# Down projection of the expert FFN: the 64-row tail of the hidden dimension, its weight loads, gating, hi/lo split and matmuls

A Trainium2 kernel in raw Bass, reviewed for correctness before it was run.

## The reference

~~~python
import numpy as np
import jax
import jax.numpy as jnp
def _softmax(x, axis=-1):
    return jax.nn.softmax(x, axis=axis)
def _gelu(x):
    return jax.nn.gelu(x, approximate=True)
def _silu(x):
    return jax.nn.silu(x)
def _sigmoid(x):
    return jax.nn.sigmoid(x)
def _layernorm(x, axis=-1, eps=1e-05):
    m = jnp.mean(x, axis=axis, keepdims=True)
    v = jnp.var(x, axis=axis, keepdims=True)
    return (x - m) / jnp.sqrt(v + eps)
def _scatter_add(tgt, idx, src, axis=0):
    return tgt.at[idx].add(src)
def _segment_sum(src, seg, n):
    return jax.ops.segment_sum(src, seg, n)
kernel_name = 'mk_prb_d1_jaxref_r8_678f8f'
def setup_inputs(seed: int=0):
    np.random.seed(seed)
    _w = jnp.asarray
    def _L0_attn_setup():
        import jax, jax.numpy as jnp
        import numpy as np
        B, T, H = (4, 512, 256)
        G_EPS = 0.5
        LN_EPS = 1e-05
        INIT_STD = 0.02
        def _g_log(x):
            return jnp.where(x >= 0, jnp.log(jax.nn.relu(x) + G_EPS), -jax.nn.softplus(-x))
        key = jax.random.key(seed)
        ks = jax.random.split(key, 4)
        return {'hidden_states': jax.random.normal(ks[0], (B, T, H), jnp.float32), 'W_z': jax.random.normal(ks[1], (H, H), jnp.float32) * INIT_STD, 'b_z': jnp.zeros((H,), jnp.float32), 'W_h': jax.random.normal(ks[2], (H, H), jnp.float32) * INIT_STD, 'b_h': jnp.zeros((H,), jnp.float32), 'ln_w': jnp.ones((H,), jnp.float32), 'ln_b': jnp.zeros((H,), jnp.float32), 'h0': jax.random.normal(ks[3], (H,), jnp.float32) * INIT_STD}
    _L0_attn_in = _L0_attn_setup()
    def _L0_ffn_setup():
        import jax, jax.numpy as jnp
        import numpy as np
        NUM_EXPERTS = 8
        TOP_K = 2
        HIDDEN = 256
        FFN = 704
        BATCH, SEQ = (2, 128)
        key = jax.random.key(seed)
        ks = jax.random.split(key, 5)
        scale = 0.02
        hidden_states = jax.random.normal(ks[0], (BATCH, SEQ, HIDDEN), dtype=jnp.float32)
        w_gate = jax.random.normal(ks[1], (NUM_EXPERTS, HIDDEN), dtype=jnp.float32) * scale
        w1 = jax.random.normal(ks[2], (NUM_EXPERTS, FFN, HIDDEN), dtype=jnp.float32) * scale
        w2 = jax.random.normal(ks[3], (NUM_EXPERTS, HIDDEN, FFN), dtype=jnp.float32) * scale
        w3 = jax.random.normal(ks[4], (NUM_EXPERTS, FFN, HIDDEN), dtype=jnp.float32) * scale
        return {'hidden_states': hidden_states, 'w_gate': w_gate, 'w1': w1, 'w2': w2, 'w3': w3}
    _L0_ffn_in = _L0_ffn_setup()
    _d = {'L0_attn_hidden_states': _L0_attn_in['hidden_states'], 'L0_attn_W_z': _L0_attn_in['W_z'], 'L0_attn_b_z': _L0_attn_in['b_z'], 'L0_attn_W_h': _L0_attn_in['W_h'], 'L0_attn_b_h': _L0_attn_in['b_h'], 'L0_attn_ln_w': _L0_attn_in['ln_w'], 'L0_attn_ln_b': _L0_attn_in['ln_b'], 'L0_attn_h0': _L0_attn_in['h0'], 'L0_ffn_w_gate': _L0_ffn_in['w_gate'], 'L0_ffn_w1': _L0_ffn_in['w1'], 'L0_ffn_w2': _L0_ffn_in['w2'], 'L0_ffn_w3': _L0_ffn_in['w3']}
    _x0 = _d['L0_attn_hidden_states']
    _d['L0_attn_hidden_states'] = jax.random.normal(jax.random.fold_in(jax.random.key(seed), 1), (2, 1024, 256), dtype=_x0.dtype)
    del _x0
    return _d
def reference(L0_attn_hidden_states, L0_attn_W_z, L0_attn_b_z, L0_attn_W_h, L0_attn_b_h, L0_attn_ln_w, L0_attn_ln_b, L0_attn_h0, L0_ffn_w_gate, L0_ffn_w1, L0_ffn_w2, L0_ffn_w3):
    def _L0_attn_ref(hidden_states, W_z, b_z, W_h, b_h, ln_w, ln_b, h0):
        import jax, jax.numpy as jnp
        import numpy as np
        B, T, H = (4, 512, 256)
        G_EPS = 0.5
        LN_EPS = 1e-05
        INIT_STD = 0.02
        def _g_log(x):
            return jnp.where(x >= 0, jnp.log(jax.nn.relu(x) + G_EPS), -jax.nn.softplus(-x))
        Bc, Tc, Hc = hidden_states.shape
        k = hidden_states @ W_z.T + b_z
        log_z = -jax.nn.softplus(-k)
        log_coeffs = -jax.nn.softplus(k)
        log_tilde_h = _g_log(hidden_states @ W_h.T + b_h)
        log_h0 = jnp.broadcast_to(_g_log(h0), (Bc, 1, Hc))
        log_values = jnp.concatenate([log_h0, log_z + log_tilde_h], axis=1)
        a_star = jnp.pad(jnp.cumsum(log_coeffs, axis=-1), ((0, 0), (1, 0), (0, 0)))
        log_h = a_star + jax.lax.cumlogsumexp(log_values - a_star, axis=1)
        log_h = (log_h - log_h.mean()) / jnp.std(log_h, ddof=1)
        h = jnp.exp(log_h)[:, 1:, :]
        x = h + hidden_states
        mu = x.mean(axis=-1, keepdims=True)
        var = x.var(axis=-1, keepdims=True)
        return (x - mu) * jax.lax.rsqrt(var + LN_EPS) * ln_w + ln_b
    def _L0_ffn_ref(hidden_states, w_gate, w1, w2, w3):
        import jax, jax.numpy as jnp
        import numpy as np
        NUM_EXPERTS = 8
        TOP_K = 2
        HIDDEN = 256
        FFN = 704
        BATCH, SEQ = (2, 128)
        B, S, D = hidden_states.shape
        x = hidden_states.reshape(-1, D)
        router_logits = x @ w_gate.T
        routing_weights = jax.nn.softmax(router_logits.astype(jnp.float32), axis=-1)
        routing_weights, selected_experts = jax.lax.top_k(routing_weights, TOP_K)
        routing_weights = routing_weights / jnp.sum(routing_weights, axis=-1, keepdims=True)
        routing_weights = routing_weights.astype(x.dtype)
        out = jnp.zeros_like(x)
        for e in range(NUM_EXPERTS):
            expert_weight = jnp.sum(routing_weights * (selected_experts == e), axis=-1, keepdims=True)
            h = jax.nn.silu(x @ w1[e].T) * (x @ w3[e].T)
            out = out + h @ w2[e].T * expert_weight
        return out.reshape(B, S, D)
    x = L0_attn_hidden_states
    xn = _layernorm(x, axis=-1)
    x = x + _L0_attn_ref(xn, L0_attn_W_z, L0_attn_b_z, L0_attn_W_h, L0_attn_b_h, L0_attn_ln_w, L0_attn_ln_b, L0_attn_h0) + _L0_ffn_ref(xn, L0_ffn_w_gate, L0_ffn_w1, L0_ffn_w2, L0_ffn_w3)
    return x
_drawn_inputs = setup_inputs
def setup_inputs(seed=0):
    import zlib
    import numpy as np
    out = dict(_drawn_inputs(seed))
    spreads = {'L0_attn_b_z': (0.0, 1.18),
     'L0_attn_b_h': (0.0, 0.939),
     'L0_attn_ln_w': (1.0, 0.2),
     'L0_attn_ln_b': (0.0, 0.389)}
    factors = {'L0_attn_h0': 64.0,
     'L0_ffn_w_gate': 6.286,
     'L0_ffn_w1': 5.52,
     'L0_ffn_w2': 5.451,
     'L0_ffn_w3': 5.452,
     'L0_attn_W_h': 6.592}
    for name, (base, spread) in spreads.items():
        noise = np.random.default_rng([zlib.crc32(name.encode()), seed]).standard_normal(out[name].shape)
        drawn = base * np.exp(spread * noise) if base else spread * noise
        out[name] = jnp.asarray(drawn.astype(out[name].dtype))
    for name, factor in factors.items():
        out[name] = (out[name] * factor).astype(out[name].dtype)
    return out
~~~

## The kernel before

This version passed the check below.

Parts that the change does not touch are left out, as marked.

~~~python
import concourse.bass as bass
from concourse import mybir
from contextlib import ExitStack
P = 128
B, T, D = 2, 1024, 256
NTOK = B * T
NT = NTOK // P
Q = D // P
E, F = 8, 704
NTILES = (2 * NTOK + E * (P - 1)) // P
ORDER = (0, 2, 1, 3)
AT = (0, 0, 1, 2)
DEEP = 4
NCOL = -(-NTILES // DEEP) * DEEP + DEEP
LOOP = 4
SURE = 2 * NTOK // P + 1
FULL = F // P
HC = FULL + 1
TAIL = F - FULL * P
W13 = Q * 2 * F
WMAIN = W13 + FULL * D
WALL = WMAIN + D
LOADS = 5 * 16
PARTS_OF_H = 4
PIECES = 4
WP = WALL // PIECES
SMALL = [("wg", Q * E), ("bias", 2 * Q), ("h0", Q), ("wzh", Q * 2 * D), ("ln", 2 * D)]
FIRST = Q * E + 3 * Q
CH = 512
NCH = NTOK // CH
LN_EPS = 1e-5
NSTAT = B * (T + 1) * D
XD = D + 2
PARTS = [(0, 256), (256, 512), (512, F)]
SPLIT = 512
WARM = 96
FILL = 8
LAST_FILL = 12
BIG = 3.0e38
def build_program(nc, x, small, w_main, w_tail, out, xn_dram):
    fp32, f32r, i32 = mybir.dt.float32, mybir.dt.float32r, mybir.dt.int32
    u32, bf16 = mybir.dt.uint32, mybir.dt.bfloat16
    ALU, ACT, AX = mybir.AluOpType, mybir.ActivationFunctionType, mybir.AxisListType
    ds = bass.ds
    ctx = ExitStack()
    with ctx:
        def sb(name, shape, dt=fp32):
            return ctx.enter_context(nc.sbuf_tensor(name, shape, dt))
        def sem(name):
            return ctx.enter_context(nc.semaphore(name))
# ... lines 51 to 54 left out
        M = xnT_M[:, :].rearrange("p (g t) -> p g t", g=4)
        U = sb("U", [P, 2 * NTOK])
        Ug = U[:, :].rearrange("p (g t) -> p g t", g=4)
        A = sb("A", [P, 2 * NTOK])
        Ag = A[:, :].rearrange("p (g t) -> p g t", g=4)
        wbuf = sb("wbuf", [P, 2, 2, WALL], f32r)
        wflat = wbuf[:, :, :, :].rearrange("p s h n -> p (s h n)")
        raw = sb("raw", [P, WALL])
        tmp = sb("tmp", [P, 6, Q * CH])
        tflat = tmp[:, :, :].rearrange("p a n -> p (a n)")
        def grid(v):
            return v.rearrange("p (q n) -> p q n", q=Q)
        def chunk_of(v, c):
            return grid(v[:, :])[:, :, c * CH:(c + 1) * CH]
        nns = [grid(tmp[:, 2 + c, :]) for c in range(NCH)]
        l2s = [grid(tmp[:, c, :]) for c in range(2)] + nns[2:]
        g_h = tflat[:, 0:F]
        sl = tflat[:, F:2 * F]
        Dg = tmp[:, 2:6, :]
        hst = sb("hst", [P, 4 * P])
        eps = sb("eps", [P, 1])
        hT = sb("hT", [P, 2, HC * P], f32r)
        xT = sb("xT", [P, 2, 2, D], f32r)
        onehot_tile = hT[:, :, :].rearrange("p a n -> p (a n)")[:, 0:2 * NT * NCOL]
        onehot_pos = xT[:, :, :, :].rearrange("p a b n -> p a (b n)")
        work = sb("work", [P, DEEP * (XD + D)])
        xg = work[:, 0:DEEP * XD].rearrange("p (k d) -> p k d", d=XD)
        ysb = work[:, DEEP * XD:DEEP * (XD + D)].rearrange("p (k d) -> p k d", d=D)
        small_sb = sb("small_sb", [P, sum(n for _, n in SMALL)])
        where, start = {}, 0
        for name, n in SMALL:
            where[name] = small_sb[:, start:start + n]
            start += n
# ... lines 88 to 93 left out
        nmean = sb("nmean", [P, NT])
        ident = sb("ident", [P, P])
        tri = sb("tri", [P, P])
        ones = sb("ones", [P, P])
# ... lines 98 to 139 left out
        ht_at = [0]
        def pt(cols):
            ht_at[0] += cols
            return hflat[:, ht_at[0] - cols:ht_at[0]]
        cmp8 = pt(NCOL * E)
        ntile, tend, tstart, last = (pt(E) for _ in range(4))
        when = pt(3 * (E - 1))
        due = wflat[:, 2 * WALL:2 * WALL + NCOL * 3 * (E - 1)]
        plan_f, eid_f = pt(NCOL + 1), pt(NCOL)
        PS = ctx.enter_context(nc.psum_tensor("PS", [P, 8 * 512], fp32))
        up_wide = PS[:, 0:2 * 512].rearrange("p (n m c) -> p n m c", n=2, m=2)
        w1_ps = [up_wide[:, :, 0, :], PS[:, 2 * 512:2 * 512 + F - SPLIT]]
        w3_ps = [up_wide[:, :, 1, :], PS[:, 2 * 512 + F - SPLIT:2 * 512 + 2 * (F - SPLIT)]]
        sls = [sl[:, 0:SPLIT].rearrange("p (n c) -> p n c", n=2), sl[:, SPLIT:F]]
        g_hs = [g_h[:, 0:SPLIT].rearrange("p (n c) -> p n c", n=2), g_h[:, SPLIT:F]]
        hT_ps = PS[:, 3 * 512:3 * 512 + HC * P]
        xT_ps = PS[:, 5 * 512:5 * 512 + D].rearrange("p (q n) -> p q n", q=Q)
        y_ps = PS[:, 6 * 512:6 * 512 + D]
        stat_ps = PS[:, 7 * 512:7 * 512 + 4]
        tr_ps = PS[:, 7 * 512:8 * 512]
        cumh_ps = PS[:, 7 * 512:8 * 512]
        xT0_ps, xT1_ps = (PS[:, b * 512:b * 512 + D].rearrange("p (q n) -> p q n", q=Q) for b in (7, 6))
        k_ps = PS[:, 0:2 * CH]
        yh_ps = PS[:, 2 * CH:4 * CH]
        cum_ps = PS[:, 4 * CH:6 * CH]
        rank_ps = PS[:, 6 * 512:6 * 512 + NT * E]
        tot_ps = PS[:, 6 * 512 + 128:6 * 512 + 128 + NT * E]
        table_ps = PS[:, 6 * 512 + 256:6 * 512 + 256 + NCOL]
        logit_ps = PS[:, 7 * 512:7 * 512 + NT * E]
        warm_ps = PS[:, 7 * 512 + 256:7 * 512 + 256 + P]
        s_x = [sem(f"x_loaded{g}") for g in range(8)]
        s_small = sem("small_inputs_loaded")
        s_large = sem("projections_loaded")
        s_raw = sem("expert_loaded")
        s_const = sem("constants_made")
        s_pool = sem("pool_steps")
        s_dve = sem("dve_steps")
# ... lines 177 to 227 left out
        s_silu = sem("silu_ready")
        s_g = sem("gated_ready")
        s_ht = sem("gated_transposed")
        s_hhi = sem("h_hi_ready")
        s_hlo = sem("h_lo_ready")
        s_dn = sem("down_done")
        s_y = sem("y_copied")
# ... lines 235 to 271 left out
                    eng.nop(nofuse=True)
            nest(SURE)
            if end:
                end(used)
        def wslot(e, part, a):
            return wflat[:, ds(e % 2 * (2 * WALL) + (a + part * WALL), WP)]
        @block.sync
        def _(sp):
            for g in range(0, 8, 2):
                sp.dma_start(xn[:, 2 * g:2 * g + 2, :],
                             x[256 * g:256 * (g + 1), :].rearrange("(t p) d -> p t d", p=P)).then_inc(s_x[g], 16)
            sp.wait_ge(s_x[6], 16)
            for q in range(PIECES - 1):
                sp.dma_start(raw[:, q * WP:(q + 1) * WP], w_main[0][:, q * WP:(q + 1) * WP]).then_inc(s_raw, 16)
            sp.dma_start(raw[:, WP * (PIECES - 1):WMAIN], w_main[0][:, WP * (PIECES - 1):WMAIN]).then_inc(s_raw, 16)
            sp.dma_start(raw[P - TAIL:P, WMAIN:WALL], w_tail[0]).then_inc(s_raw, 16)
            sp.dma_start(out[0:NTOK, :].rearrange("(a r) d -> a (r d)", a=P),
                         x.rearrange("(a r) d -> a (r d)", a=P)).then_inc(s_fill, 16)
            sp.wait_ge(s_xn, NT - 4)
            sp.wait_ge(s_xo, 4)
            sp.wait_ge(s_rw, 1)
            for g in range(4):
                sp.dma_start(xn_dram[512 * g:512 * (g + 1), :].rearrange("(t p) d -> p t d", p=P),
                             xrow[:, 4 * g:4 * g + 4, :]).then_inc(s_xnd, 16)
            with sp.Fori(1, E) as e:
                def row(w, a, b):
                    return w[ds(e, 1)][:, :, a:b].rearrange("a p n -> (a p) n")
                for q in range(PIECES):
                    sp.wait_ge(s_w, PIECES * e - (PIECES - 1) + q)
                    sp.dma_start(raw[:, q * WP:min((q + 1) * WP, WMAIN)],
                                 row(w_main, q * WP, min((q + 1) * WP, WMAIN))).then_inc(s_raw, 16)
                sp.dma_start(raw[P - TAIL:P, WMAIN:WALL], row(w_tail, 0, D)).then_inc(s_raw, 16)
        @block.gpsimd
        def _(pool):
            n = [0]
            def step(ins):
                n[0] += 1
                ins.then_inc(s_pool, 1)
                pool.wait_ge(s_pool, n[0])
            pool.memset(ident[:, :], 0.0).then_inc(s_const, 1)
            pool.memset(ones[:, :], 1.0).then_inc(s_const, 1)
            pool.memset(tri[:, :], 1.0).then_inc(s_const, 1)
            pool.memset(ones_b[:, :], 1.0).then_inc(s_const, 1)
            pool.memset(tri_b[:, :], 1.0).then_inc(s_const, 1)
            pool.memset(raw[0:P - TAIL, WMAIN:WALL], 0.0).then_inc(s_const, 1)
            pool.wait_ge(s_const, 6)
            pool.affine_select(out=ident[:, :], in_=ident[:, :], compare_op=ALU.not_equal, fill=1.0, base=0,
                               pattern=[[-1, P]], channel_multiplier=1).then_inc(s_const, 1)
            pool.affine_select(out=tri[:, :], in_=tri[:, :], compare_op=ALU.is_gt, fill=0.0, base=0,
                               pattern=[[1, P]], channel_multiplier=-1).then_inc(s_const, 1)
            pool.affine_select(out=tri_b[:, :], in_=tri_b[:, :], compare_op=ALU.is_gt, fill=0.0, base=0,
                               pattern=[[1, P]], channel_multiplier=-1).then_inc(s_const, 1)
            pool.iota(iota_c[:, :], [[1, P]], base=0, channel_multiplier=0,
                      allow_small_or_imprecise_dtypes=True).then_inc(s_const, 1)
            pool.iota(id_f.rearrange("p (k t) -> p k t", k=2), [[NTOK, 2], [P, NT]], base=1, channel_multiplier=1,
                      allow_small_or_imprecise_dtypes=True).then_inc(s_const, 1)
            pool.iota(pad_row, [[0, NCOL]], base=NTOK + 1, channel_multiplier=1,
                      allow_small_or_imprecise_dtypes=True).then_inc(s_const, 1)
            pool.memset(eps[:, :], LN_EPS).then_inc(s_const, 1)
            pool.wait_ge(s_const, 13)
            for g in range(4):
                pool.wait_ge(s_mr, g + 1)
                for t in (4 * g, 4 * g + 2, 4 * g + 3):
                    pool.tensor_scalar(xn[:, t, :], xn[:, t, :], rstd[:, t:t + 1], nmean[:, t:t + 1],
                                       ALU.mult, ALU.add).then_inc(s_xn, 1)
            pool.wait_ge(s_xnd, 64)
            pool.wait_ge(s_gix, 1)
            def gather(j):
                if j >= DEEP:
                    pool.wait_ge(s_xt, j - DEEP + 1)
                    pool.wait_ge(s_ws, j - DEEP + 1)
                k = j % DEEP
                pool.indirect_dma_start(xg[:, k, :], None, xn_dram,
                                        bass.IndirectOffsetOnAxis(gidx[:, j:j + 1], 0)).then_inc(s_gt[k], 16)
            def rows_added(j, parts):
# ... lines 347 to 362 left out
            def split_due(before, j):
                done = pool.value_load(plan[0:1, ds(j + 1, 1)], min_val=0, max_val=PIECES * (E - 1))
                with pool.If(before < done):
                    with pool.Fori(before, done) as p:
                        part = pool.snap(p % PIECES * WP)
                        hold(pool, s_hi, p + (PIECES + 1))
                        lo, hi = (wslot(p // PIECES + 1, n, part) for n in (1, 0))
                        pool.tensor_tensor(lo, raw[:, ds(part, WP)], hi.bitcast(fp32), ALU.subtract).then_inc(s_w, 1)
                return done
            for j in range(DEEP + 1):
# ... lines 373 to 403 left out
                whole = pool.value_load(tiles_whole[0:1, 0:1], min_val=SURE - 1, max_val=NTILES - 1)
                hold(pool, s_st, whole * 16)
                hold(pool, s_y, used + 1)
                pool.indirect_dma_start(out, bass.IndirectOffsetOnAxis(scol[:, 0:1], 0),
                                        hst[:, 0:D], None, compute_op=ALU.add).then_inc(s_st, 16)
                hold(pool, s_st, 16 * used)
            tail(pool, tile, end, drain)
        @block.scalar
        def _(act):
            for g in range(1, 8, 2):
                if g == 5:
                    act.dma_start(small_sb[:, 0:FIRST], small[:, 0:FIRST]).then_inc(s_small, 16)
                act.dma_start(xn[:, 2 * g:2 * g + 2, :],
                              x[256 * g:256 * (g + 1), :].rearrange("(t p) d -> p t d", p=P)).then_inc(s_x[g], 16)
            act.dma_start(small_sb[:, FIRST:], small[:, FIRST:]).then_inc(s_large, 16)
            act.wait_ge(s_const, 13)
            act.preload_act_table_set("sqrt_and_others")
            e_steps = [0]
            def chain(ins):
                e_steps[0] += 1
                ins.then_inc(s_e, 1)
                act.wait_ge(s_e, e_steps[0])
            def deviations(g):
                act.wait_ge(s_var0, g + 1)
                act.activation(std[:, 4 * g:4 * g + 4], mv[:, 4 * g:4 * g + 4, 1], ACT.Sqrt,
                               bias=eps[:, :]).then_inc(s_std0, 1)
            def normal(g):
                act.wait_ge(s_mr, g + 1)
                t = 4 * g + 1
                act.activation(xn[:, t, :], xn[:, t, :], ACT.Identity, scale=rstd[:, t:t + 1],
                               bias=nmean[:, t:t + 1]).then_inc(s_xo, 1)
            def evacuate(m):
                act.wait_ge(s_xtr, m + 1)
                act.activation(xnT[:, :, 2 * P * m:2 * P * (m + 1)].rearrange("p q (t n) -> p t q n", t=2),
                               PS[:, (4 + m % 2) * 512:(5 + m % 2) * 512].rearrange("p (t q n) -> p t q n", t=2, q=Q),
                               ACT.Copy).then_inc(s_xnT, 1)
            def k_part(c):
# ... lines 441 to 510 left out
            def h_hi(j):
                act.wait_ge(s_ht, j + 1)
                act.wait_ge(s_dn, j + 0)
                act.activation(hT[:, 0, :], hT_ps, ACT.Copy).then_inc(s_hhi, 1)
            def silu(j):
                for n in range(2):
                    act.wait_ge(s_up, 2 * j + (n + 1))
                    act.activation(sls[n], w1_ps[n], ACT.Silu).then_inc(s_silu, 1)
            def split_due(before, j):
                done = act.value_load(plan[0:1, ds(j + 1, 1)], min_val=0, max_val=PIECES * (E - 1))
                with act.If(before < done):
                    with act.Fori(before, done) as p:
                        part = act.snap(p % PIECES * WP)
                        hold(act, s_raw, p // PIECES * LOADS + 2 * LOADS)
                        act.activation(wslot(p // PIECES + 1, 0, part), raw[:, ds(part, WP)], ACT.Copy).then_inc(s_hi, 1)
                return done
            act.wait_ge(s_uc[0], 2)
# ... lines 528 to 530 left out
            act.wait_ge(s_ht, 1)
            act.activation(hT[:, 0, :], hT_ps, ACT.Copy).then_inc(s_hhi, 1)
            split_due(0, 0)
            def y_copy(j):
                act.wait_ge(s_dn, j + 1)
                act.wait_ge(s_ws, j + 1)
                if j >= DEEP:
                    act.wait_ge(s_st, 16 * (j - DEEP + 1))
                act.activation(ysb[:, j % DEEP, :], y_ps, ACT.Copy, scale=wrow[:, j:j + 1]).then_inc(s_y, 1)
            def decay(r):
                act.wait_ge(s_D, r + 1)
# ... lines 542 to 624 left out
            def last_copy(used):
# ... lines 626 to 628 left out
                hold(act, s_dn, used)
                act.activation(hst[:, 0:D], y_ps, ACT.Copy, scale=wrow[:, NCOL:NCOL + 1]).then_inc(s_y, 1)
            tail(act, tile, last_copy)
        @block.vector
        def _(dve):
# ... lines 634 to 642 left out
            def scales(g):
# ... lines 644 to 646 left out
                dve.scalar_tensor_tensor(nmean[:, group], mv[:, group, 0], -1.0, rstd[:, group], ALU.mult,
                                         ALU.mult).then_inc(s_mr, 1)
            for g in range(4):
                dve.wait_ge(s_x[2 * g], 16)
# ... lines 651 to 663 left out
            dve.wait_ge(s_small, 16)
            dve.tensor_scalar(u0t[:, 0, :], h0_sb, 0.0, None, ALU.min).then_inc(s_u0i, 1)
            dve.tensor_scalar(u0t[:, 1, :], h0_sb, 0.0, None, ALU.max).then_inc(s_u0i, 1)
            dve.tensor_scalar(nbias[:, :], bias_sb[:, 1, :], -1.0, None, ALU.mult).then_inc(s_nb, 1)
            dve.wait_ge(s_raw, LOADS)
            for q in range(PIECES):
                dve.tensor_copy(wbuf[:, 0, 0, q * WP:(q + 1) * WP], raw[:, q * WP:(q + 1) * WP]).then_inc(s_hi, 1)
            for q in range(PIECES):
                dve.wait_ge(s_hi, q + 1)
                hi, lo = (wbuf[:, 0, n, q * WP:(q + 1) * WP] for n in range(2))
                dve.tensor_tensor(lo, raw[:, q * WP:(q + 1) * WP], hi.bitcast(fp32), ALU.subtract).then_inc(s_w, 1)
            dve.wait_ge(s_lg, 1)
            def te(v):
# ... lines 677 to 682 left out
            for k, (mx, src) in enumerate(((m1, logit), (m2, t_b))):
                idx = idx8[:, k * NT:(k + 1) * NT]
                step(dve.tensor_reduce(mx, te(src), AX.X, ALU.max))
                if k:
                    dve.tensor_tensor(w12[:, 0, :], m2, m1, ALU.subtract).then_inc(s_zin, 1)
                step(dve.tensor_tensor(te(t_a), te(src), over_e(mx), ALU.is_equal))
                step(dve.scalar_tensor_tensor(te(t_a), ramp, float(P), te(t_a), ALU.subtract, ALU.mult))
# ... lines 690 to 697 left out
            step(dve.reciprocal(xrow[:, :, D], w12[:, 0, :]))
            dve.tensor_tensor(xrow[:, :, D + 1], w12[:, 1, :], xrow[:, :, D], ALU.mult).then_inc(s_rw, 1)
            dve.wait_ge(s_rank, 1)
            et = "p (e t) -> p e t"
# ... lines 702 to 726 left out
            step(dve.tensor_tensor(oh, oh.bitcast(fp32), id_f.rearrange("p (s a) -> p s a", a=1)
                                   .to_broadcast([P, 2 * NT, NCOL]), ALU.mult))
            cols = iota_c[:, 0:NCOL].rearrange("p (c a) -> p c a", a=1)
            n_at = len(AT) - 1
            def tile_experts():
# ... lines 732 to 734 left out
                step(dve.tensor_reduce(eid_f, c8, AX.X, ALU.add))
                step(dve.tensor_scalar(eid_f, eid_f, float(E - 1), None, ALU.min))
                step(dve.tensor_copy(eid[:, :], eid_f))
                step(dve.tensor_scalar(last, tend, -1.0, None, ALU.add))
# ... lines 739 to 747 left out
                step(dve.tensor_tensor(when3, when3, last[:, 0:E - 1].rearrange("p (a e) -> p a e", a=1)
                                       .to_broadcast([P, n_at, E - 1]), ALU.min))
            def tile_plan():
                was = due.rearrange("p (c w) -> p c w", c=NCOL)
# ... lines 752 to 767 left out
            step(dve.tensor_copy(dtab, table_ps))
            step(dve.scalar_tensor_tensor(dpad, dtab, 0.0, pad_row, ALU.is_equal, ALU.mult))
            step(dve.tensor_scalar(dtab, dtab, -1.0, None, ALU.add))
            step(dve.tensor_scalar(dtok, dtab, float(NTOK), float(-NTOK), ALU.is_ge, ALU.mult))
            step(dve.tensor_tensor(dtok, dtok, dtab, ALU.add))
            dve.tensor_scalar(gidx[:, :], dtok, 0.0, None, ALU.max).then_inc(s_gix, 1)
# ... lines 774 to 796 left out
            def less_n(c):
                dve.wait_ge(s_yr, 4 * c + 4)
                u_wait(c)
                u_step(c, dve.tensor_tensor(chunk_of(U, c), chunk_of(U, c), nns[c], ALU.subtract))
            def less_l2(c):
                dve.wait_ge(s_l2, c + 1)
                u_wait(c)
                u_step(c, dve.tensor_tensor(chunk_of(U, c), chunk_of(U, c), l2s[c], ALU.subtract))
            def add_cumsum(c):
                dve.wait_ge(s_cum, c + 1)
# ... lines 807 to 809 left out
                a_step(c, ins)
                dve.wait_ge(s_ac[c], 1)
                dve.sem_inc(s_E, 1)
            def add_half(c, q):
                n = 2 * (c - 2) + (1 - q)
                dve.wait_ge(s_cumh, n + 1)
                u_wait(c)
                u_step(c, dve.tensor_tensor(chunk_of(U, c)[:, q, :], chunk_of(U, c)[:, q, :], cumh_ps, ALU.add))
                a_step(c, dve.tensor_tensor(chunk_of(A, c)[:, q, :], chunk_of(A, c)[:, q, :], cumh_ps, ALU.add))
            def x_lo(j, slot, src=xT_ps):
                dve.wait_ge(s_xhi, j + 1)
                hi, lo = (xT[:, slot, n, :].rearrange("p (q n) -> p q n", q=Q) for n in range(2))
                dve.tensor_tensor(lo, src, hi.bitcast(fp32), ALU.subtract).then_inc(s_xlo, 1)
            def h_lo(j):
                dve.wait_ge(s_hhi, j + 1)
                dve.tensor_tensor(hT[:, 1, :], hT_ps, hT[:, 0, :].bitcast(fp32), ALU.subtract).then_inc(s_hlo, 1)
            def gate(j):
                for n in range(2):
                    dve.wait_ge(s_silu, 2 * j + (n + 1))
                    dve.tensor_tensor(g_hs[n], sls[n], w3_ps[n], ALU.mult).then_inc(s_g, 1)
            def run_max(r):
                g = ORDER[r]
                for c in (2 * (g % 2), 2 * (g % 2) + 1):
                    dve.wait_ge(s_uc[c], u_steps[c])
                dve.tensor_tensor_scan(M[:, g, :], Ug[:, g, :], Ug[:, g, :], u0[:, g:g + 1],
                                       ALU.max, ALU.max).then_inc(s_M, 1)
            def max_steps(r):
                g = ORDER[r]
                dve.wait_ge(s_M, r + 1)
                dve.tensor_tensor(Dg[:, r, 0:1], u0[:, g:g + 1], M[:, g, 0:1], ALU.subtract)
                dve.tensor_tensor(Dg[:, r, 1:T], M[:, g, 0:T - 1], M[:, g, 1:T], ALU.subtract).then_inc(s_D, 1)
            def less_max(r):
                g = ORDER[r]
                dve.tensor_tensor(Ug[:, g, :], Ug[:, g, :], M[:, g, :], ALU.subtract).then_inc(s_Em, 1)
            def run_scan(r):
                g = ORDER[r]
                dve.wait_ge(s_De, r + 1)
                dve.wait_ge(s_Ee, r + 1)
                dve.tensor_tensor_scan(Ug[:, g, :], Dg[:, r, :], Ug[:, g, :], 1.0, ALU.mult,
                                       ALU.add).then_inc(s_S, 1)
            def plus_max(r):
# ... lines 851 to 853 left out
            def logh(r):
                g = ORDER[r]
                dve.wait_ge(s_L, r + 1)
                for c in (2 * (g % 2), 2 * (g % 2) + 1):
                    dve.wait_ge(s_ac[c], a_steps[c])
                dve.tensor_tensor(Ag[:, g, :], Ug[:, g, :], Ag[:, g, :], ALU.subtract).then_inc(s_lh, 1)
            def log_stats(r):
                g = ORDER[r]
# ... lines 862 to 865 left out
            def sums():
                step(log_stats(3))
                step(dve.bn_aggr(gs[:, 0:2], gst[:, :, :].rearrange("p a b -> p (a b)")))
                step(dve.tensor_reduce(gs[:, 2:3], u0[:, :], AX.X, ALU.add))
                dve.scalar_tensor_tensor(gs[:, 3:4], gs[:, 0:1], float(2 * NTOK), gs[:, 2:3], ALU.mult,
                                         ALU.add).then_inc(s_mean_in, 1)
            def squares():
                dve.wait_ge(s_mean, 1)
                step(dve.tensor_scalar(gs[:, 4:5], stat_ps[:, 0:1], 1.0 / NSTAT, None, ALU.mult))
                step(dve.tensor_scalar(gs[:, 5:6], gs[:, 0:1], gs[:, 4:5], None, ALU.subtract))
                step(dve.scalar_tensor_tensor(gs[:, 6:7], gs[:, 5:6], gs[:, 5:6], gs[:, 1:2], ALU.mult, ALU.add))
                step(dve.tensor_scalar(gs[:, 10:14], u0[:, :], gs[:, 4:5], None, ALU.subtract))
                step(dve.tensor_tensor(gs[:, 10:14], gs[:, 10:14], gs[:, 10:14], ALU.mult))
                step(dve.tensor_reduce(gs[:, 14:15], gs[:, 10:14], AX.X, ALU.add))
                dve.scalar_tensor_tensor(gs[:, 7:8], gs[:, 6:7], float(2 * NTOK), gs[:, 14:15], ALU.mult,
                                         ALU.add).then_inc(s_var_in, 1)
            def normaliser():
                dve.wait_ge(s_std, 1)
                step(dve.reciprocal(gs[:, 8:9], gs[:, 15:16]))
                step(dve.scalar_tensor_tensor(gs[:, 9:10], gs[:, 4:5], -1.0, gs[:, 8:9], ALU.mult, ALU.mult))
                dve.sem_inc(s_norm, 1)
            def row_stats(m):
# ... lines 888 to 902 left out
            def last_norm(m):
                for t in range(2 * m, 2 * m + 2):
                    ins = dve.scalar_tensor_tensor(xn[:, t, :], xn[:, t, :], mv[:, t, 0:1], lnwb[:, 0, :],
                                                   ALU.subtract, ALU.mult)
                ins.then_inc(s_p2, 1)
                dve.wait_ge(s_p2, 2 * m + 1)
                for t in range(2 * m, 2 * m + 2):
                    ins = dve.scalar_tensor_tensor(xn[:, t, :], xn[:, t, :], rstd[:, t:t + 1], lnwb[:, 1, :],
                                                   ALU.mult, ALU.add)
                ins.then_inc(s_p2, 1)
            def slot_weight(j):
                k = j % DEEP
                dve.wait_ge(s_gt[k], 16 * (j // DEEP + 1))
                dve.scalar_tensor_tensor(wrow[:, j:j + 1], xg[:, k, D:D + 1], first_pick[:, j:j + 1],
                                         xg[:, k, D + 1:D + 2], ALU.mult, ALU.max).then_inc(s_ws, 1)
            softplus(0)
            softplus(1)
# ... lines 920 to 929 left out
            dve.wait_ge(s_u0b, 2)
            step(dve.tensor_tensor(u0t[:, 5, :], u0t[:, 3, :], u0t[:, 4, :], ALU.subtract))
            for b in range(B):
                step(dve.tensor_tensor(u0[:, :].rearrange("p (q b) -> p q b", b=B)[:, :, b], u0t[:, 5, :],
# ... lines 934 to 956 left out
            def after(j):
# ... lines 958 to 993 left out
                if 25 <= j <= 32:
                    last_norm(j - 25)
            def tile(i, u, hooks=False):
                j = LOOP * i + (1 + u)
                gate(j)
# ... lines 999 to 1002 left out
                    between(j)
                h_lo(j)
                if hooks:
                    after(j)
            for i in range(8):
                for u in range(LOOP):
                    tile(i, u, True)
            tail(dve, tile)
        @block.tensor
        def _(pe):
            pe.wait_ge(s_const, 5)
            def warm(times):
                for _ in range(times):
                    pe.matmul(warm_ps, ones_b[:, :], ones_b[:, :], start=True, stop=True)
            warm(WARM)
            pe.wait_ge(s_const, 13)
            pe.wait_ge(s_small, 16)
            def project(c, mat, parts=(0, 1, 2, 3)):
                base = 2 * CH * mat
                if c and mat == 0:
                    pe.wait_ge(s_kb, 2 * c)
                if c and mat == 1:
                    pe.wait_ge(s_yr, 4 * c)
                for n in parts:
                    qo, q = n // Q, n % Q
                    ins = pe.matmul(PS[:, base + qo * CH:base + (qo + 1) * CH],
                                    wzh_sb[:, q, mat, qo * P:(qo + 1) * P], xnT[:, q, c * CH:(c + 1) * CH],
                                    start=(q == 0), stop=(q == Q - 1))
                if n == 3:
                    ins.then_inc(s_k if mat else s_kp, 1)
            def cumsum(c):
# ... lines 1034 to 1036 left out
                pe.matmul(cum_ps[:, 0:CH], tri[:, :], chunk_of(A, c)[:, 0, :], start=True, stop=True)
                pe.matmul(cum_ps[:, CH:2 * CH], ones[:, :], chunk_of(A, c)[:, 0, :], start=True, stop=False)
                pe.matmul(cum_ps[:, CH:2 * CH], tri[:, :], chunk_of(A, c)[:, 1, :], start=False,
                          stop=True).then_inc(s_cum, 1)
            def half_cumsum(c, q):
# ... lines 1042 to 1045 left out
                if q:
                    pe.matmul(cumh_ps, ones[:, :], chunk_of(A, c)[:, 0, :], start=True, stop=False)
                pe.matmul(cumh_ps, tri[:, :], chunk_of(A, c)[:, q, :], start=(q == 0), stop=True).then_inc(s_cumh, 1)
            def logits(k):
# ... lines 1050 to 1055 left out
            for m in range(NT // 2):
# ... lines 1057 to 1060 left out
                for t in range(2):
                    for q in range(Q):
                        col = (4 + m % 2) * 512 + (t * Q + q) * P
                        ins = pe.transpose(PS[:, col:col + P], xn[:, 2 * m + t, q * P:(q + 1) * P], ident[:, :])
                ins.then_inc(s_xtr, 1)
                if m < 2:
# ... lines 1067 to 1090 left out
            def x_tile(j, k, val, dst=xT_ps):
                pe.wait_ge(s_gt[k], val)
                for q in range(Q):
                    ins = pe.transpose(dst[:, q, :], xg[:, k, q * P:(q + 1) * P], ident[:, :])
                ins.then_inc(s_xt, 1)
            project(3, 0)
# ... lines 1097 to 1109 left out
            def up(j, slot, e, late=None):
                pe.wait_ge(s_xlo, j + 1)
                hold(pe, s_w, PIECES * e + (PIECES - 1))
                def products(w):
                    for parts in ((0, 1), (2,)):
                        if late and 2 in parts:
                            late()
                        for q in range(Q):
                            for xpart, wpart in ((0, 0), (0, 1), (1, 0)):
                                for n in parts:
                                    at, cols = 512 * n, 2 * (PARTS[n][1] - PARTS[n][0])
                                    ins = pe.matmul(PS[:, at:at + cols], xT[:, slot, xpart, q * P:(q + 1) * P],
                                                    wbuf[:, w, wpart, q * 2 * F + at:q * 2 * F + at + cols],
                                                    start=(q == 0 and xpart == 0 and wpart == 0),
                                                    stop=(q == Q - 1 and xpart == 1))
                        ins.then_inc(s_up, 1)
                either(e, products)
            def down(j, e):
                pe.wait_ge(s_w, PIECES * e + PIECES)
                pe.wait_ge(s_y, j + 1)
                hold(pe, s_hhi, j + 1)
                def products(w):
                    for hpart, wparts in ((0, (0, 1)), (1, (0,))):
                        if hpart:
                            hold(pe, s_hlo, j + 1)
                        for c in range(HC):
                            for wpart in wparts:
                                ins = pe.matmul(y_ps, hT[:, hpart, c * P:(c + 1) * P],
                                                wbuf[:, w, wpart, W13 + c * D:W13 + (c + 1) * D],
                                                start=(c == 0 and hpart == 0 and wpart == 0),
                                                stop=(c == HC - 1 and hpart == 1))
                    ins.then_inc(s_dn, 1)
                either(e, products)
            def h_tile(j):
                for c in range(HC):
                    if c * P in (0, SPLIT):
                        pe.wait_ge(s_g, 2 * j + (2 if c else 1))
                    a = min(c * P, F - P)
                    ins = pe.transpose(hT_ps[:, c * P:(c + 1) * P], g_h[:, a:a + P], ident[:, :])
                ins.then_inc(s_ht, 1)
            pe.wait_ge(s_kb, 2 * NCH)
            up(0, 0, 0, lambda: pe.wait_ge(s_yr, 4 * NCH))
            pe.wait_ge(s_E, 2)
            h_tile(0)
            pe.wait_ge(s_eid, 1)
            def expert(j):
                return pe.value_load(eid[0:1, ds(j, 1)], min_val=0, max_val=E - 1)
            r_before, r_e = pe.alloc_register("expert_before"), pe.alloc_register("expert")
            pe.reg_mov(r_before, 0)
            pe.reg_mov(r_e, expert(1))
            def sum_all(src, col, s_in, s_out):
                pe.wait_ge(s_in, 1)
                pe.matmul(stat_ps[:, col:col + 1], ones[:, :], src, start=True, stop=True).then_inc(s_out, 1)
            def h_back(m):
# ... lines 1164 to 1166 left out
                for t in range(2):
                    for q in range(Q):
                        col, at = (t * Q + q) * P, q * NTOK + (2 * m + t) * P
                        ins = pe.transpose(tr_ps[:, col:col + P], A[:, at:at + P], ident[:, :])
                ins.then_inc(s_htr, 1)
            def between(j):
# ... lines 1173 to 1176 left out
            def behind(j):
                if j == 17:
                    sum_all(gs[:, 3:4], 0, s_mean_in, s_mean)
                if j == 18:
                    sum_all(gs[:, 7:8], 2, s_var_in, s_var)
            def tile(i, u, hooks=False):
                j = LOOP * i + (1 + u)
                before, e = (pe.snap(r, min_val=0, max_val=E - 1) for r in (r_before, r_e))
# ... lines 1185 to 1202 left out
def kernel(**inputs):
# ... lines 1204 to 1210 left out
    dn = w2.transpose(0, 2, 1)
    main = _np.concatenate([up.reshape(E, P, W13),
                            dn[:, 0:FULL * P].reshape(E, FULL, P, D).transpose(0, 2, 1, 3).reshape(E, P, FULL * D)], 2)
    zh = _np.stack([a["L0_attn_W_z"].T, a["L0_attn_W_h"].T], 1)
    small = {
# ... lines 1216 to 1221 left out
    arrays = {
        "x": a["L0_attn_hidden_states"].reshape(NTOK, D),
        "small": _np.concatenate([small[name].reshape(P, n) for name, n in SMALL], 1),
        "w_main": main,
        "w_tail": dn[:, FULL * P:],
    }
    arrays = {k: _np.ascontiguousarray(v) for k, v in arrays.items()}
    nc = _bacc.Bacc("TRN2", target_bir_lowering=False, num_devices=1)
    f32 = _mybir.dt.float32
    args = [nc.dram_tensor(n, v.shape, f32, kind="ExternalInput").ap() for n, v in arrays.items()]
    args.append(nc.dram_tensor("out", [NTOK + P, D], f32, kind="ExternalOutput").ap())
    args.append(nc.dram_tensor("xn_dram", [NTOK, XD], f32).ap())
# ... lines 1234 to 1237 left out
~~~

## The change

The FFN width 704 leaves a 64-row tail after five full 128-row chunks. The tail used to be padded with zero weights and put through the same three f32r products as the full chunks. This version loads the tail weights into both partition halves of `raw` and computes the gated tail twice, so that its transpose fills all 128 partitions. The lower half of the tail in `hT[:, 0]` is then replaced by the low part of the split, so two matmuls, against the high and the low weights, cover the tail where three were needed. The zero memset of the padding disappears, and the constant and load counts are adjusted to match.

~~~diff
--- before.py
+++ after.py
@@ -19,9 +19,9 @@
 TAIL = F - FULL * P
 W13 = Q * 2 * F
 WMAIN = W13 + FULL * D
 WALL = WMAIN + D
-LOADS = 5 * 16
+LOADS = 6 * 16
 PARTS_OF_H = 4
 PIECES = 4
 WP = WALL // PIECES
 SMALL = [("wg", Q * E), ("bias", 2 * Q), ("h0", Q), ("wzh", Q * 2 * D), ("ln", 2 * D)]
@@ -67,10 +67,10 @@
         def chunk_of(v, c):
             return grid(v[:, :])[:, :, c * CH:(c + 1) * CH]
         nns = [grid(tmp[:, 2 + c, :]) for c in range(NCH)]
         l2s = [grid(tmp[:, c, :]) for c in range(2)] + nns[2:]
-        g_h = tflat[:, 0:F]
-        sl = tflat[:, F:2 * F]
+        g_h = tflat[:, 0:F + TAIL]
+        sl = tflat[:, F + TAIL:2 * F + TAIL]
         Dg = tmp[:, 2:6, :]
         hst = sb("hst", [P, 4 * P])
         eps = sb("eps", [P, 1])
         hT = sb("hT", [P, 2, HC * P], f32r)
@@ -151,8 +151,9 @@
         w1_ps = [up_wide[:, :, 0, :], PS[:, 2 * 512:2 * 512 + F - SPLIT]]
         w3_ps = [up_wide[:, :, 1, :], PS[:, 2 * 512 + F - SPLIT:2 * 512 + 2 * (F - SPLIT)]]
         sls = [sl[:, 0:SPLIT].rearrange("p (n c) -> p n c", n=2), sl[:, SPLIT:F]]
         g_hs = [g_h[:, 0:SPLIT].rearrange("p (n c) -> p n c", n=2), g_h[:, SPLIT:F]]
+        w3_tail = PS[:, 2 * 512 + F - SPLIT + FULL * P - SPLIT:2 * 512 + 2 * (F - SPLIT)]
         hT_ps = PS[:, 3 * 512:3 * 512 + HC * P]
         xT_ps = PS[:, 5 * 512:5 * 512 + D].rearrange("p (q n) -> p q n", q=Q)
         y_ps = PS[:, 6 * 512:6 * 512 + D]
         stat_ps = PS[:, 7 * 512:7 * 512 + 4]
@@ -283,9 +284,10 @@
             sp.wait_ge(s_x[6], 16)
             for q in range(PIECES - 1):
                 sp.dma_start(raw[:, q * WP:(q + 1) * WP], w_main[0][:, q * WP:(q + 1) * WP]).then_inc(s_raw, 16)
             sp.dma_start(raw[:, WP * (PIECES - 1):WMAIN], w_main[0][:, WP * (PIECES - 1):WMAIN]).then_inc(s_raw, 16)
-            sp.dma_start(raw[P - TAIL:P, WMAIN:WALL], w_tail[0]).then_inc(s_raw, 16)
+            for half in range(2):
+                sp.dma_start(raw[half * TAIL:(half + 1) * TAIL, WMAIN:WALL], w_tail[0]).then_inc(s_raw, 16)
             sp.dma_start(out[0:NTOK, :].rearrange("(a r) d -> a (r d)", a=P),
                          x.rearrange("(a r) d -> a (r d)", a=P)).then_inc(s_fill, 16)
             sp.wait_ge(s_xn, NT - 4)
             sp.wait_ge(s_xo, 4)
@@ -299,9 +301,10 @@
                 for q in range(PIECES):
                     sp.wait_ge(s_w, PIECES * e - (PIECES - 1) + q)
                     sp.dma_start(raw[:, q * WP:min((q + 1) * WP, WMAIN)],
                                  row(w_main, q * WP, min((q + 1) * WP, WMAIN))).then_inc(s_raw, 16)
-                sp.dma_start(raw[P - TAIL:P, WMAIN:WALL], row(w_tail, 0, D)).then_inc(s_raw, 16)
+                for half in range(2):
+                    sp.dma_start(raw[half * TAIL:(half + 1) * TAIL, WMAIN:WALL], row(w_tail, 0, D)).then_inc(s_raw, 16)
         @block.gpsimd
         def _(pool):
             n = [0]
             def step(ins):
@@ -312,10 +315,9 @@
             pool.memset(ones[:, :], 1.0).then_inc(s_const, 1)
             pool.memset(tri[:, :], 1.0).then_inc(s_const, 1)
             pool.memset(ones_b[:, :], 1.0).then_inc(s_const, 1)
             pool.memset(tri_b[:, :], 1.0).then_inc(s_const, 1)
-            pool.memset(raw[0:P - TAIL, WMAIN:WALL], 0.0).then_inc(s_const, 1)
-            pool.wait_ge(s_const, 6)
+            pool.wait_ge(s_const, 5)
             pool.affine_select(out=ident[:, :], in_=ident[:, :], compare_op=ALU.not_equal, fill=1.0, base=0,
                                pattern=[[-1, P]], channel_multiplier=1).then_inc(s_const, 1)
             pool.affine_select(out=tri[:, :], in_=tri[:, :], compare_op=ALU.is_gt, fill=0.0, base=0,
                                pattern=[[1, P]], channel_multiplier=-1).then_inc(s_const, 1)
@@ -327,9 +329,9 @@
                       allow_small_or_imprecise_dtypes=True).then_inc(s_const, 1)
             pool.iota(pad_row, [[0, NCOL]], base=NTOK + 1, channel_multiplier=1,
                       allow_small_or_imprecise_dtypes=True).then_inc(s_const, 1)
             pool.memset(eps[:, :], LN_EPS).then_inc(s_const, 1)
-            pool.wait_ge(s_const, 13)
+            pool.wait_ge(s_const, 12)
             for g in range(4):
                 pool.wait_ge(s_mr, g + 1)
                 for t in (4 * g, 4 * g + 2, 4 * g + 3):
                     pool.tensor_scalar(xn[:, t, :], xn[:, t, :], rstd[:, t:t + 1], nmean[:, t:t + 1],
@@ -415,9 +417,9 @@
                     act.dma_start(small_sb[:, 0:FIRST], small[:, 0:FIRST]).then_inc(s_small, 16)
                 act.dma_start(xn[:, 2 * g:2 * g + 2, :],
                               x[256 * g:256 * (g + 1), :].rearrange("(t p) d -> p t d", p=P)).then_inc(s_x[g], 16)
             act.dma_start(small_sb[:, FIRST:], small[:, FIRST:]).then_inc(s_large, 16)
-            act.wait_ge(s_const, 13)
+            act.wait_ge(s_const, 12)
             act.preload_act_table_set("sqrt_and_others")
             e_steps = [0]
             def chain(ins):
                 e_steps[0] += 1
@@ -821,13 +823,19 @@
                 hi, lo = (xT[:, slot, n, :].rearrange("p (q n) -> p q n", q=Q) for n in range(2))
                 dve.tensor_tensor(lo, src, hi.bitcast(fp32), ALU.subtract).then_inc(s_xlo, 1)
             def h_lo(j):
                 dve.wait_ge(s_hhi, j + 1)
-                dve.tensor_tensor(hT[:, 1, :], hT_ps, hT[:, 0, :].bitcast(fp32), ALU.subtract).then_inc(s_hlo, 1)
+                dve.tensor_tensor(hT[:, 1, 0:FULL * P], hT_ps[:, 0:FULL * P], hT[:, 0, 0:FULL * P].bitcast(fp32),
+                                  ALU.subtract)
+                dve.tensor_tensor(hT[0:TAIL, 0, FULL * P:], hT_ps[0:TAIL, FULL * P:],
+                                  hT[0:TAIL, 0, FULL * P:].bitcast(fp32), ALU.subtract).then_inc(s_hlo, 1)
             def gate(j):
                 for n in range(2):
                     dve.wait_ge(s_silu, 2 * j + (n + 1))
-                    dve.tensor_tensor(g_hs[n], sls[n], w3_ps[n], ALU.mult).then_inc(s_g, 1)
+                    ins = dve.tensor_tensor(g_hs[n], sls[n], w3_ps[n], ALU.mult)
+                    if n:
+                        ins = dve.tensor_tensor(g_h[:, F:], sl[:, FULL * P:], w3_tail, ALU.mult)
+                    ins.then_inc(s_g, 1)
             def run_max(r):
                 g = ORDER[r]
                 for c in (2 * (g % 2), 2 * (g % 2) + 1):
                     dve.wait_ge(s_uc[c], u_steps[c])
@@ -1014,9 +1022,9 @@
             def warm(times):
                 for _ in range(times):
                     pe.matmul(warm_ps, ones_b[:, :], ones_b[:, :], start=True, stop=True)
             warm(WARM)
-            pe.wait_ge(s_const, 13)
+            pe.wait_ge(s_const, 12)
             pe.wait_ge(s_small, 16)
             def project(c, mat, parts=(0, 1, 2, 3)):
                 base = 2 * CH * mat
                 if c and mat == 0:
@@ -1131,22 +1139,23 @@
                 def products(w):
                     for hpart, wparts in ((0, (0, 1)), (1, (0,))):
                         if hpart:
                             hold(pe, s_hlo, j + 1)
-                        for c in range(HC):
+                        for c in range(FULL):
                             for wpart in wparts:
-                                ins = pe.matmul(y_ps, hT[:, hpart, c * P:(c + 1) * P],
-                                                wbuf[:, w, wpart, W13 + c * D:W13 + (c + 1) * D],
-                                                start=(c == 0 and hpart == 0 and wpart == 0),
-                                                stop=(c == HC - 1 and hpart == 1))
+                                pe.matmul(y_ps, hT[:, hpart, c * P:(c + 1) * P],
+                                          wbuf[:, w, wpart, W13 + c * D:W13 + (c + 1) * D],
+                                          start=(c == 0 and hpart == 0 and wpart == 0), stop=False)
+                    for wpart in range(2):
+                        ins = pe.matmul(y_ps, hT[:, 0, FULL * P:], wbuf[:, w, wpart, WMAIN:WALL],
+                                        start=False, stop=(wpart == 1))
                     ins.then_inc(s_dn, 1)
                 either(e, products)
             def h_tile(j):
                 for c in range(HC):
                     if c * P in (0, SPLIT):
                         pe.wait_ge(s_g, 2 * j + (2 if c else 1))
-                    a = min(c * P, F - P)
-                    ins = pe.transpose(hT_ps[:, c * P:(c + 1) * P], g_h[:, a:a + P], ident[:, :])
+                    ins = pe.transpose(hT_ps[:, c * P:(c + 1) * P], g_h[:, c * P:(c + 1) * P], ident[:, :])
                 ins.then_inc(s_ht, 1)
             pe.wait_ge(s_kb, 2 * NCH)
             up(0, 0, 0, lambda: pe.wait_ge(s_yr, 4 * NCH))
             pe.wait_ge(s_E, 2)
~~~

## The check

The check is the build for the chip, then a run in the instruction-level simulator with its race detector on. The run must end, and the outputs must be finite and agree with the reference within bounds. The ways it can end:

A. it passes
B. a data race: two accesses to the same memory (SBUF, PSUM or DRAM) that nothing orders, a PSUM bank conflict among them
C. a semaphore race: a wait that different increments can meet, or an increment or clear that is not ordered with a wait and can change what the wait sees
D. deadlock or hang: instructions wait on each other for ever, whether the build finds the cycle, the simulator stops, or the run times out
E. NaN or inf turns up in an output or on the way
F. wrong values: finite, but they differ from the reference by more than the check allows
G. a read of memory that was never written or still holds another tile's data, or an access out of bounds
H. the build refuses the kernel: no space, an operand or instruction that the hardware rules do not allow, or a check of the builder such as low-precision accumulation
I. the chip stops the program with an error

## The review, before the run

The sizes are FULL = 5, TAIL = 64, HC = 6, W13 = 2816, WMAIN = 4096, WALL = 4352 and WP = 1088.

**hT tail, now written by two engines (highest risk).**
- ACT writes `hT[:, 0, :]` and raises `s_hhi`. DVE waits `s_hhi` and overwrites `hT[0:TAIL, 0, FULL * P:]` in place.
- PE's first pass reads only `range(FULL)`, columns 0..639, so it is disjoint from DVE's 640..767.
- PE reads the tail only after `hold(pe, s_hlo, j + 1)`.
- The next ACT write waits `s_dn`, which now sits on the last tail matmul. The chain DVE, `s_hlo`, PE, `s_dn`, ACT is closed.
- The first `h_lo` instruction carries no increment and relies on in-order DVE completion. `max_steps` and `last_norm` already do the same in the version that passed.
- The two DVE operations touch disjoint columns, so there is no same-engine read after write.
- `hT[:, 1, 640:768]` is no longer written, and `down` no longer reads it.

**Algebra.**
- After the transpose of `g_h[:, 640:768]`, partitions 0..63 and 64..127 both hold hidden rows 640..703.
- After `h_lo` they hold lo and hi. Both weight halves hold the same 64 rows.
- The two matmuls give (lo+hi)·w_hi and (lo+hi)·w_lo. Nothing is lost, and a lo·lo term is added.
- `start` is true once, on the first matmul. `stop` is true on the last tail matmul.

**Gate.**
- `w3_tail` is PS columns 1344..1407, offset 128 in `w3_ps[1]`, which is hidden 640..703. `sl[:, 640:]` and `g_h[:, 704:768]` are each 64 wide.
- `s_g` still rises twice per tile. Its second increment is on the duplicate product, so `h_tile` from c = 4 on sees both writes.
- PE's wait on that count comes before it overwrites bank 2, and before `s_up` lets ACT rewrite `sl`.

**tmp aliasing.**
- `g_h` is now 0..767 and `sl` is 768..1471. `Dg` and `nns` start at 2048, so they are clear.
- Both parts of `silu` and `gate` overlap the same `l2s` buffers as before. Half 0 of `sl` already reached into `tmp[:, 1]`, and the new columns 1408..1471 lie in that same chunk. The old ordering against `less_l2` therefore covers them.
- A view carved at `tflat[:, 2 * F:]` in the omitted lines would collide. `l2s[1]` fills that space early, which makes such a view unlikely.

**raw and s_raw.**
- Expert 0 issues 3 + 1 + 2 loads and each later expert 4 + 2, so six DMAs make 96 = LOADS.
- ACT waits `p // PIECES * LOADS + 2 * LOADS`, at most 768 = 8·96.
- Both tail DMAs follow the q = 3 wait, `s_w >= 4e`, so the previous expert's last piece (3264..4351) has been consumed.
- Both halves of the tail are loaded, so removing the memset leaves no unwritten bytes.

**s_const.**
- Five memsets, three selects, three iotas and eps make 12. The visible final waits are all 12, and the pool's mid wait is 5.
- PE's early wait for 5 still covers `ones_b`, the fourth increment.
- A wait for 13 in an omitted line would hang. DVE appears to get the constants through `s_lg`.

**Weight slots.**
- The low tail weights are now read at the end of `down`. The pool rewrites a low slot only after ACT rewrites the matching high slot, which was already read through the last matmul.
- So no new ordering is needed there.

**PSUM.**
- `hT_ps` covers banks 3 and 4. ACT reads it first, then DVE after `s_hhi`.
- PE rewrites it only after the next tile's `s_g`, which follows both `h_lo` operations in DVE order.
- Each DVE operation has one PSUM input, as the Trainium skill's PSUM page requires. The new DVE operands all start at partition 0.

**Dtypes and build.** The in-place f32r write with an fp32 bitcast input already appears on `oh`. No allocation grows.

**Least trusted place:** the widened `tflat` range, because other views may lie in the omitted lines. The in-place `h_lo` tail is next, but its chain closes.

A 89%, B 4%, C 1%, D 2%, E 0.5%, F 2%, G 0.5%, H 1%, I 0%.

Forecast: A.

## The result

The version passed the check. It also gave the right result on a Trainium2 chip.

## Which parts matter

Each of these was run through the same check:

- the change without its part at lines 303 to 317 (from `sp.dma_start(raw[P - TAIL:P, WMAIN:WALL], row(w_tail, 0, D)).then_inc(`) of the kernel before: failed with a data race ("RaceCondition: Single-core race (core 0) / READ(eps) without proper synchronization with prior op WRITE(eps) which is Pool instruction #18, but this READ is only synchronized with Pool instructions through #17. / Prior Instruction I-132 :  PL Memset out=[dt.float32@eps_set:[[1, 128], [1, 1]]] mode=Const constant=925353388  update:S[constants_made]++1")
- the change without its part at lines 1018 to 1148 (from `pe.wait_ge(s_const, 13)`) of the kernel before: deadlocked ("DeadlockException: Deadlock detected! / simulate(): machine quiescent with 35 timeline(s) still parked — deadlock: /   core 0 I-143: parked on SemWait { wait: SyncWait { sync_type: semaphore, id: 121, ant_name: Some("group_scales_ready"), wait_mode: sem_ge_imm, wait_value: Some(3), wait_reg: None }, receive_overhead_ns: 35 }")

## Why

**The tail of `hT[:, 0]`.** This is the riskiest place, because ACT and DVE both write columns 640..767 of it. ACT's copy raises `s_hhi`, and `h_lo` begins with `dve.wait_ge(s_hhi, j + 1)`. The in-place subtract on `hT[0:TAIL, 0, FULL * P:]` carries `s_hlo`. In `down`, PE reads those columns only in the two tail matmuls, which follow `hold(pe, s_hlo, j + 1)`.

The first pass runs over `range(FULL)` and stops at column 639. Had it kept `range(HC)`, PE would read the tail with nothing to order that read against DVE's overwrite (the second partial run kept this loop, but PE was held before any `down`, so it was not seen). The next ACT write waits `s_dn`, which now sits on the last tail matmul.

**The algebra.** Partitions 0..63 hold the low part, computed from the lower copy. Partitions 64..127 hold the high part of the upper copy. They are two parts of one number only if both copies are equal.

They are, because `g_h[:, F:]` is formed from the same `sl[:, FULL * P:]` and the same PSUM columns as `g_h[:, 640:704]`. `w3_tail` is columns 1344..1407, which is offset 128 in `w3_ps[1]`. A wrong offset there would pair a low part with a foreign high part (not run).

The weights match because both halves of `raw` receive the same `w_tail` rows. The two matmuls then give (lo + hi)·w_hi and (lo + hi)·w_lo.

**`s_g`.** Its second increment of each tile is on the later of two DVE instructions. `h_tile` waits `2 * j + 2` at c = 4, before it transposes the doubled chunk. An increment on the earlier product would leave the copy uncovered (not run).

**`s_const`.** With the memset gone there are 5 memsets, 3 selects, 3 iotas and eps, which makes 12. All final waits had to fall from 13 to 12 together, and both partial runs broke on this count.

- **Without the gpsimd part**, there are still 13 increments, but ACT waits for 12. The eps memset is the thirteenth. `deviations` reads it through `bias=eps[:, :]`, and the tool reported a read of `eps` ordered only through Pool instruction #17 against the write at #18. It did not print the reading instruction.
- **Without the PE part**, `pe.wait_ge(s_const, 13)` stays while the count ends at 12. That wait stands before every PE transpose, so `s_xtr` is never raised and ACT's `evacuate` waits for ever. The printed waiter wants `group_scales_ready` at 3. By its name this is `s_mr`, which DVE's `scales` raises. That it stalls because ACT, held in `evacuate`, cannot give the later deviations is a reading through lines left out.

**`s_raw`.** Expert 0 issues 4 + 2 loads and every later expert 4 + 2, so six DMAs make `LOADS` = 96. The first partial run also left later experts at five loads, or 80. After expert 1 that gives 176, where ACT's first hold wants 192. That run stopped at the race first, so this hang was not seen.

**`tmp`.** `g_h` takes columns 0..767 and `sl` takes 768..1471. `nns` and `Dg` begin at 2048. The new columns lie in `tmp[:, 1]`, which half 0 of `sl` already reached.

**What is not settled.** The two partial runs show that the constant counts are needed. Neither reached a verdict on the doubled gate, the in-place split or the two-matmul tail. For those, the evidence is the pass of the whole version and the right result on the chip. No run measured speed.

## On a chip

The version gave the right result on a Trainium2 chip, so little stays open for these inputs. A simulator pass alone would not settle timing-dependent hazards on silicon; the Trainium skill's PSUM page says colliding reads mostly return wrong data, near the edge of the overlap even without an error. Here the code orders the accesses with `s_hhi`, `s_hlo`, `s_g` and `s_dn`.

## The review in hindsight

The forecast was right. The deciding step was the chain on `hT`: the first pass reads "columns 0..639, so it is disjoint from DVE's 640..767", the tail is read only after `s_hlo`, and `s_dn` on the last tail matmul frees the buffer.

The count of 12 for `s_const` was also worked out term by term, with the remark that "A wait for 13 in an omitted line would hang". The partial run that kept PE's 13 deadlocked. The other slip, a wait one short of the increments, was not spelled out, although it is the one that uncovers `eps`.

One gap is small. The algebra bullet says both halves "hold hidden rows 640..703", and that they then hold lo and hi, but does not say that the sum is right only if the two copies are equal. The two products in `gate` show that they are.

## What to carry to other kernels

When an instruction that increments a shared semaphore is added or removed, recount the total and check every waiter on every engine. A wait that stays too high deadlocks, and where one engine raises the count in order, a wait one too low leaves the last write unordered, as the two partial runs showed. Check the number of loads per trip against the constant that waits for them in the same way.
